# A change to a kernel

A Trainium2 kernel in raw Bass. Each change is traced through the code before it is run; then its result is given, and at the end why.

## The inputs

From the reference program:

~~~python
kernel_name = 'mk_gps_d2_gnn_r8_1495c2'
~~~

The reference program's inputs, by name, type and shape:

~~~text
x: float32 [6250, 256]
src: int32 [200000]
dst: int32 [200000]
edge_type_8: int32 [200000]
node_type_4: int32 [6250]
L0_gnn_k_linears: float32 [4, 256, 256]
L0_gnn_q_linears: float32 [4, 256, 256]
L0_gnn_v_linears: float32 [4, 256, 256]
L0_gnn_a_linears: float32 [4, 256, 256]
L0_gnn_relation_att: float32 [8, 4, 64, 64]
L0_gnn_relation_msg: float32 [8, 4, 64, 64]
L0_gnn_relation_pri: float32 [8, 4]
L0_gnn_skip: float32 [4]
L0_mix_Wqkv: float32 [1536, 256]
L0_mix_Wout: float32 [256, 512]
L0_mix_bout: float32 [256]
L0_ffn_attention_mask: float32 [8, 1, 1, 512]
L0_ffn_wr: float32 [256, 1]
L0_ffn_br: float32 [1]
L0_ffn_w1: float32 [256, 1024]
L0_ffn_b1: float32 [1024]
L0_ffn_w2: float32 [1024, 256]
L0_ffn_b2: float32 [256]
L1_gnn_W1: float32 [256, 64]
L1_gnn_b1: float32 [64]
L1_gnn_g1: float32 [64]
L1_gnn_be1: float32 [64]
L1_gnn_W2: float32 [64, 2]
L1_gnn_b2: float32 [2]
L1_gnn_g2: float32 [2]
L1_gnn_be2: float32 [2]
L1_gnn_Wd: float32 [2, 256]
L1_gnn_bd: float32 [256]
L1_mix_w_norm1: float32 [256]
L1_mix_w_qkv: float32 [256, 768]
L1_mix_w_out: float32 [256, 256]
L1_mix_b_out: float32 [256]
L1_mix_w_norm2: float32 [256]
L1_ffn_Wr: float32 [256, 8]
L1_ffn_br: float32 [8]
L1_ffn_W1: float32 [8, 256, 256]
L1_ffn_b1: float32 [8, 256]
L1_ffn_g1: float32 [8, 256]
L1_ffn_be1: float32 [8, 256]
L1_ffn_m1: float32 [8, 256]
L1_ffn_v1: float32 [8, 256]
L1_ffn_W2: float32 [8, 256, 256]
L1_ffn_b2: float32 [8, 256]
L1_ffn_g2: float32 [8, 256]
L1_ffn_be2: float32 [8, 256]
L1_ffn_m2: float32 [8, 256]
L1_ffn_v2: float32 [8, 256]
L1_ffn_Wo: float32 [8, 256, 256]
L1_ffn_bo: float32 [8, 256]
~~~

## The kernel

This version passes the check below. Parts that the changes do not touch are left out, as marked.

~~~python
from contextlib import ExitStack
import numpy as np
import concourse.bass as bass
from concourse import mybir
F32 = mybir.dt.float32
I32 = mybir.dt.int32
U32 = mybir.dt.uint32
ALU = mybir.AluOpType
ACT = mybir.ActivationFunctionType
AX = mybir.AxisListType
P = 128
N = 6250
# ... lines 13 to 15 left out
NP = NT * P
NB = 50
BW = 126
RB = 13
T = RB * P
G = 8
GROUPS = 208
FULL = E // P
REST = E - FULL * P
NEG = -1.0e30
R, H, DK = 8, 4, 64
C_CNT, C_LAST, C_M, C_EX, C_V = 0, 1, 2, 6, 10
CW = C_V + D
class Chain:
    def __init__(self, eng, sem):
        self.eng, self.sem, self.n, self.base = eng, sem, 0, 0
# ... lines 32 to 41 left out
        self.outer, self.per = self.n, per
# ... lines 43 to 48 left out
def wait_after(eng, sems, i, s, back=0, per=1, less=0):
    j = s - back
    count = (i + j // len(sems) + 1) * per - less
    if not (isinstance(count, int) and count <= 0):
        eng.wait_ge(sems[j % len(sems)], count)
def wait_count(eng, sem, count):
    if not (isinstance(count, int) and count <= 0):
        eng.wait_ge(sem, count)
def in_turns(eng, groups, slots, parts, peeled=1):
    most = max(ahead for ahead, _ in parts)
    least = min(ahead for ahead, _ in parts)
    assert most <= slots and least >= -slots and groups % slots == 0
    def written_out(turns):
        for k in turns:
            for ahead, part in parts:
                if 0 <= k + ahead < groups:
                    part((k + ahead) // slots, (k + ahead) % slots)
    written_out(range(-most, peeled * slots))
    with eng.Fori(peeled, groups // slots - 1) as i:
        for s in range(slots):
            for ahead, part in parts:
                part(i + (s + ahead) // slots, (s + ahead) % slots)
    written_out(range(groups - slots, groups - least))
def index_tables(nc, sem, bank, c, dram, src, dst, etype):
    with ExitStack() as ctx:
        def sbt(name, shape, dt=F32):
            return ctx.enter_context(nc.sbuf_tensor(name, shape, dt))
        raw = sbt("raw_edges", [P, 4, RB, P], I32)
        prev_i = sbt("prev_i", [P, RB], I32)
# ... lines 78 to 86 left out
        wide, wide_i = sbt("block_steps", [P, NB]), sbt("block_steps_i", [P, NB], I32)
        first = sbt("first_step", [P, NB])
# ... lines 89 to 94 left out
        slot_i = sbt("carry_slot_i", [P, 1], I32)
        tile_f = sbt("tile_f", [P, RB])
        tile_i = sbt("tile_i", [P, RB], I32)
        blk = sbt("blk", [P, RB])
        blk_i = sbt("blk_i", [P, RB], I32)
# ... lines 100 to 106 left out
        cols = sbt("cols_s", [P, T // G, 3, G], F32)
        ends = sbt("ends_s", [P, T // G, 2, G], F32)
        loaded, filled, dve, tabled, counted, spread = (sem(x) for x in (
            "edges_loaded", "edges_filled", "index_chain", "tile_rows_written", "tiles_counted", "tile_counts_spread"))
        ready, gathered, turned, copied, stored = (sem(x) for x in (
# ... lines 112 to 116 left out
        def _(sp):
            sp.wait_ge(filled, 3)
            for n, (a, off) in enumerate(((dst, 0), (dst, 1), (src, 0), (etype, 0))):
                sp.dma_start(raw[:, n, 0:12, :], a[off:off + 12 * P * P].rearrange("(b p j) -> p b j", p=P, j=P)).then_inc(loaded, 16)
                rows = FULL - 12 * P
                sp.dma_start(raw[0:rows, n, 12, :],
                             a[off + 12 * P * P:off + FULL * P].rearrange("(p j) -> p j", j=P)).then_inc(loaded, 16)
                sp.dma_start(raw[rows:rows + 1, n, 12, 0:REST - off],
                             a[FULL * P + off:E].rearrange("(a j) -> a j", a=1)).then_inc(loaded, 16)
            last = dst[0:FULL * P].rearrange("(t j) -> t j", j=P)[:, P - 1:P]
            sp.dma_start(prev_i[1:P, 0:1], last[0:P - 1, :], allow_slow_non_contiguous=True).then_inc(loaded, 16)
            for b in range(1, RB):
                rows = min(P, FULL - (b * P - 1))
                sp.dma_start(prev_i[0:rows, b:b + 1], last[b * P - 1:b * P - 1 + rows, :],
                             allow_slow_non_contiguous=True).then_inc(loaded, 16)
# ... lines 132 to 140 left out
            sp.dma_start(dram["blocks"].rearrange("(b p) -> p b", p=P), blk_i[:], allow_slow_non_contiguous=True).then_inc(stored, 16)
            sp.wait_ge(copied, RB)
            sp.dma_start(dram["cols"].rearrange("p k c g -> p (k c g)"),
                         cols[:].rearrange("p k c g -> p (k c g)")).then_inc(stored, 16)
# ... lines 145 to 148 left out
        def _(v):
# ... lines 150 to 153 left out
            v.wait_ge(loaded, 16 * (12 + RB))
# ... lines 155 to 176 left out
            ch.link(v.tensor_scalar(last[:], bank[0][:, 0:NB], -1.0, float(T - 1), ALU.mult, ALU.add))
# ... lines 178 to 183 left out
            ch.link(v.tensor_tensor_scan(first[:], wide[:], c["zero"][:, 0:NB], 0.0, ALU.add, ALU.add))
            ch.link(v.tensor_tensor(first[:], first[:], wide[:], ALU.subtract))
            ch.done(v.memset(shift[:, 0:1], 0.0))
            ch.done(v.tensor_tensor(shift[:, 1:NB], last[:, 0:NB - 1], first[:, 1:NB], ALU.subtract))
# ... lines 188 to 190 left out
            ch.done(v.tensor_tensor(cmp[:], first[:, 1:NB].unsqueeze(1).broadcast_to([P, RB, NB - 1]),
# ... lines 192 to 204 left out
            ch.link(v.tensor_scalar(final[:], tile_f[:], -1.0, float(T - 1), ALU.mult, ALU.add))
# ... lines 206 to 214 left out
            v.wait_ge(gathered, 16 * RB)
# ... lines 216 to 229 left out
            for b in range(RB):
                v.wait_ge(turned, b + 1)
                k0, k1 = b * P // G, (b + 1) * P // G
                for x in range(5):
                    o = (ends if x % 2 else cols)[:, k0:k1, x // 2, :]
                    if x < 2:
                        o = o.bitcast(I32)
# ... lines 237 to 241 left out
        def _(g):
            g.wait_ge(ready, 1)
            g.wait_ge(tabled, 16)
            for b in range(RB):
                g.indirect_dma_start(out=st[:, b, :, :].rearrange("p c j -> p (c j)"), out_offset=None,
                                     in_=dram["tile_rows"],
                                     in_offset=bass.IndirectOffsetOnAxis(ap=tile_i[:, b:b + 1].bitcast(U32), axis=0)
                                     ).then_inc(gathered, 16)
        @block.tensor
        def _(t):
# ... lines 252 to 254 left out
            t.wait_ge(gathered, 16 * RB)
            t.wait_ge(inblock, 1)
            for b in range(RB):
# ... lines 258 to 261 left out
                ins.then_inc(turned, 1)
def constants(nc, sb, sem):
    ident = sb("ident", [P, P])
    iota_i = sb("iota_i", [P, P], I32)
    iota = sb("iota", [P, P])
    pcol_i = sb("pcol_i", [P, 1], I32)
    pcol = sb("pcol", [P, 1])
    tile_no_i = sb("tile_no_i", [P, RB], I32)
# ... lines 270 to 294 left out
def layernorm_turned(nc, sem, name, bank, c, x_dram, xt, xn_dram=None):
    with ExitStack() as ctx:
        def sbt(nm, shape, dt=F32):
            return ctx.enter_context(nc.sbuf_tensor(f"{name}_{nm}", shape, dt))
# ... lines 299 to 308 left out
        x_in, stats_made, var_ready, sd_ready, rs_ready, xn_ready, turned, taken, stored = (
            pair(n) for n in ("x_in", "stats", "var", "sd", "rs", "xn", "turned", "taken", "stored"))
# ... lines 311 to 313 left out
        rows = x_dram.rearrange("(g t p) d -> g p t d", p=P, t=LT)
        @block.sync
        def _(sp):
            with sp.Fori(0, groups // 2) as i:
                for s in range(2):
                    sp.wait_ge(xn_ready[s], i * LT)
                    sp.dma_start(x[:, s], rows[bass.ds(i * 2 + s, 1)].rearrange("g p t d -> (g p) t d")
                                 ).then_inc(x_in[s], 16)
        @block.gpsimd
        def _(g):
            if xn_dram is not None:
                out = xn_dram.rearrange("(g t p) d -> g p t d", p=P, t=LT)
                with g.Fori(0, groups // 2) as i:
# ... lines 327 to 333 left out
        def _(v):
# ... lines 335 to 343 left out
            def normalise(i, s):
# ... lines 345 to 347 left out
                wait_after(v, turned, i, s, 2)
# ... lines 349 to 353 left out
            def take(i, s):
                wait_after(v, turned, i, s)
# ... lines 356 to 363 left out
            in_turns(v, groups, 2, ((0, normalise), (1, statistics), (-1, take)))
        @block.scalar
        def _(a):
            a.wait_ge(eps_ready, 1)
            with a.Fori(0, groups // 2) as i:
# ... lines 369 to 373 left out
        def _(t):
            with t.Fori(0, groups // 2) as i:
                for s in range(2):
# ... lines 377 to 382 left out
                    ins.then_inc(turned[s], 1)
def edge_node_tables(nc, sem, bank, c, xt, w, dram):
    with ExitStack() as ctx:
        def sbt(nm, shape, dt=F32):
            return ctx.enter_context(nc.sbuf_tensor(f"tb_{nm}", shape, dt))
# ... lines 388 to 395 left out
        types = sbt("types", [P, 2, P], I32)
# ... lines 397 to 412 left out
        def _(sp):
# ... lines 414 to 427 left out
            with sp.Fori(0, NT // 2) as i:
# ... lines 429 to 433 left out
        def _(g):
            def store(i, s):
# ... lines 436 to 442 left out
            in_turns(g, NT, 2, ((0, store),))
# ... lines 444 to 447 left out
        def _(v):
# ... lines 449 to 452 left out
            for cc in range(2):
                for half in range(2):
                    b = cc * 2 + half
                    v.wait_ge(w_turned, b + 1)
                    rr = slice(half * 4, half * 4 + 4)
# ... lines 458 to 485 left out
            in_turns(v, NT, 2, ((1, take_kv), (2, masked_rows), (0, low)))
        @block.scalar
        def _(a):
            def take_q(i, s):
                wait_after(a, q_made, i, s)
                wait_after(a, q_stored, i, s, 2, per=16)
                a.activation(q[:, s, :], bank[0][:, 0:D], ACT.Copy).then_inc(q_taken[s], 1)
            def high(i, s):
                wait_after(a, stored, i, s, 2, per=16)
                for n in range(4):
                    wait_after(a, table_made, i, s, per=8, less=6 - 2 * n)
                    kind, cc = n // 2, n % 2
                    a.activation(tab[:, s, 4:8, kind * D + cc * P:kind * D + cc * P + P],
                                 bank[2 + (2 * n + 1) % 6][:].rearrange("p (r n) -> p r n", r=4), ACT.Copy
                                 ).then_inc(high_taken[s], 1)
            in_turns(a, NT, 2, ((1, take_q), (0, high)))
        @block.tensor
        def _(t):
# ... lines 504 to 526 left out
                wait_after(t, kv_taken, i, s)
                for m in range(8):
                    n, half = m // 2, m % 2
                    kind, cc = n // 2, n % 2
                    taken = (low_taken, high_taken)[half]
                    if m < 6:
                        wait_after(t, taken, i, s, 1, per=4)
                    else:
                        wait_after(t, taken, i, s, per=4, less=3)
                    t.matmul(bank[2 + m % 6][:], kv[:, s, kind, cc, :],
                             rt[:, cc, kind, half * 4:half * 4 + 4, :].rearrange("p r n -> p (r n)"),
                             start=True, stop=True).then_inc(table_made[s], 1)
            in_turns(t, NT, 2, ((1, project), (0, relate)))
SLOTS = 4
KC = D - C_V
PACK = G // 2
BITS = 6
def blocks_of(eng, packed, k):
    word = eng.value_load(packed[0:1, bass.ds(k, 1)], min_val=0, max_val=2 ** (PACK * BITS) - 1)
    return [((word >> (n * BITS)) & (2 ** BITS - 1)).with_bounds(min_val=0, max_val=NB - 1) for n in range(PACK)]
def pack_blocks(v, ch, blocks, packed_f, packed):
    four = blocks[:].rearrange("p (m n) -> p m n", n=PACK)
    ch.link(v.tensor_copy(packed_f[:], four[:, :, PACK - 1]))
    for n in range(PACK - 2, -1, -1):
# ... lines 551 to 556 stand in the diff
        def slots(nm):
            return [sem(f"ae_{nm}{s}") for s in range(SLOTS)]
# ... lines 559 to 565 stand in the diff
        ohs = sbt("edge_hot", [P, G, P])
        sc = sbt("scores", [P, SLOTS, G * H])
        fwd = sbt("fwd", [G * H, P])
# ... lines 569 to 610 stand in the diff
            sp.wait_ge(acc_stored, 32)
        @block.gpsimd
        def _(g):
            def gather(i, s, n):
                g.indirect_dma_start(out=kv[:, s, n, :], out_offset=None, in_=dram["table"],
                                     in_offset=bass.IndirectOffsetOnAxis(ap=index[:, s, n:n + 1].bitcast(U32), axis=0)
# ... lines 617 to 628 stand in the diff
                            wait_alone(g, gate)
                        gather(i, s, n)
        @block.vector
        def _(v):
            def turn(i, s, scores, rest, adds):
                iz, sz = i + (s + 1) // SLOTS, (s + 1) % SLOTS
                ia, sa = i + (s - 1) // SLOTS, (s - 1) % SLOTS
                if adds:
                    ka = ia * SLOTS + sa
                    at = blocks_of(v, packed, ka)
                def add(n):
                    if not adds:
                        return
                    v.wait_ge(sum_copied, ka * PACK + n + 1)
                    if n or not isinstance(ka, int) or ka:
                        v.wait_ge(sum_added, ka * PACK + n)
                    o = acc[:, bass.ds(at[n], 1), :].rearrange("p b n -> p (b n)")
                    v.tensor_tensor(o, o, step_sums[:, n, :], ALU.add).then_inc(sum_added, 1)
                if scores:
                    wait_after(v, gathered, iz, sz, per=16 * G)
                    wait_after(v, expanded, iz, sz)
                    k_ = kv[:, sz, :, 0:D]
                    v.tensor_tensor(k_, k_, psum[:, 0:4, :].rearrange("p b (t d) -> p (b t) d", d=D),
# ... lines 652 to 658 stand in the diff
                add(0)
                if rest:
                    wait_after(v, swept, i, s, per=2, less=1)
                    v.tensor_tensor_scan(mx[:, ::-1], mk[:, s, 1:P + 1][:, ::-1], fwd[:, ::-1], NEG, ALU.add, ALU.max
                                         ).then_inc(swept[s], 1)
                add(1)
                if rest:
                    wait_after(v, swept, i, s, per=2)
                    v.tensor_tensor(diff[:], st, mx[:], ALU.subtract).then_inc(maxed[s], 1)
                if scores:
                    wait_after(v, multiplied, iz, sz)
                    wait_after(v, turned, iz, sz, SLOTS)
                    v.tensor_reduce(sc[:, sz, :], kv[:, sz, :, 0:D].rearrange("p g (h d) -> p g h d", d=DK), AX.X, ALU.add
                                    ).then_inc(scored[sz], 1)
                add(2)
                if rest:
                    wait_after(v, back, i, s)
                    v.tensor_tensor(kv[:, s, :, KC + C_M:KC + C_EX],
                                    bank[6][:, P:P + G * H].rearrange("p (g h) -> p g h", h=H),
                                    col[:, s, 1, :].unsqueeze(2).broadcast_to([P, G, H]), ALU.mult).then_inc(weighted[s], 1)
                add(3)
                if rest:
                    wait_after(v, exps, i, s)
                    vv = kv[:, s, :, D:2 * D].rearrange("p g (h d) -> p g h d", h=H)
                    v.tensor_tensor(vv, vv, kv[:, s, :, KC + C_EX:KC + C_V].unsqueeze(3).broadcast_to([P, G, H, DK]),
                                    ALU.mult).then_inc(weighted[s], 1)
            ch = Chain(v, pack_chain)
            v.tensor_scalar(less_p[:], c["pcol"][:], -1.0, None, ALU.mult).then_inc(place_ready, 1)
# ... lines 687 to 693 stand in the diff
            with v.Fori(1, ITER - 1) as i:
                for s in range(SLOTS):
                    turn(i, s, True, True, True)
            for s in range(SLOTS):
                turn(ITER - 1, s, s + 1 < SLOTS, True, True)
            turn(ITER, 0, False, False, True)
        @block.scalar
        def _(a):
            def copy(i, s):
                k = i * SLOTS + s
                if not isinstance(k, int) or k:
                    a.wait_ge(sum_added, k * PACK)
                    a.wait_ge(carry_stored, k * 16)
                for n in range(PACK):
                    a.wait_ge(sum_made, k * PACK + n + 1)
                    a.activation(step_sums[:, n, :], bank[4 + n % 2][:, 0:CW], ACT.Copy).then_inc(sum_copied, 1)
            def exponents(i, s):
                wait_after(a, back, i, s)
                a.activation(kv[:, s, :, KC + C_EX:KC + C_V], bank[7][:, 0:G * H].rearrange("p (g h) -> p g h", h=H),
                             ACT.Exp).then_inc(exps[s], 1)
            def store(i, s):
                k = i * SLOTS + s
                a.wait_ge(sum_copied, k * PACK + PACK)
                a.dma_start(dram["carry"][bass.ds(k * G, G)].rearrange("(m x) n -> x m n", x=2), step_sums[BW:P, :, :]
# ... lines 718 to 735 stand in the diff
                wait_after(a, node_hot, i, s, per=2, less=1)
# ... lines 737 to 743 stand in the diff
            at = []
            def look_up(i, s):
                at[:] = [t.snap(x) for x in blocks_of(t, packed, i * SLOTS + s)]
            def expand(i, s):
                wait_after(t, node_hot, i, s, per=2)
                wait_after(t, multiplied, i, s, 1)
                for n in range(G):
                    ins = t.matmul(bank[n // 2][:, (n % 2) * D:(n % 2 + 1) * D], oht[:, s, n * P:(n + 1) * P],
                                   qb[:, bass.ds(at[n // 2], 1), :].rearrange("p b d -> p (b d)"), start=True, stop=True)
                ins.then_inc(expanded[s], 1)
            def turn(i, s):
                wait_after(t, scored, i, s)
                wait_after(t, maxed, i, s, 1)
                wait_after(t, weighted, i, s, 1, per=2, less=1)
                t.transpose(bank[6][0:G * H, 0:P], sc[:, s, :], c["ident"][:]).then_inc(turned[s], 1)
            def turn_back(i, s):
                wait_after(t, maxed, i, s)
                wait_after(t, exps, i, s, 1)
                wait_alone(t, t_gate)
                t.transpose(bank[7][:, 0:G * H], diff[:], c["ident"][0:G * H, 0:G * H])
                t.transpose(bank[6][:, P:P + G * H], mx[:], c["ident"][0:G * H, 0:G * H]).then_inc(back[s], 1)
            def total(i, s):
                k = i * SLOTS + s
                wait_after(t, marked, i, s, per=2)
                wait_after(t, edge_hot, i, s)
                wait_after(t, exps, i, s)
                wait_after(t, weighted, i, s, per=2)
                for n in range(G):
                    m = n // 2
                    if n % 2 == 0 and (not isinstance(k, int) or k * PACK + m > 1):
# ... lines 774 to 779 left out
            t.wait_ge(packed_ready, 1)
            in_turns(t, GROUPS, SLOTS, ((2, look_up), (0, turn), (-1, total), (0, turn_back), (2, expand)))
BIG = float(1 << 24)
TOP = NB * BW - 1
def merge_carried(nc, sem, psum, bank, c, dram, xt_kept, xt):
    with ExitStack() as ctx:
        def sbt(nm, shape, dt=F32):
            return ctx.enter_context(nc.sbuf_tensor(f"mc_{nm}", shape, dt))
# ... lines 788 to 791 left out
        gi, si = sbt("gi", [P, 1], I32), sbt("si", [P, 1], I32)
# ... lines 793 to 797 left out
        (rows_in, keys_in, zeroed, zstored, dve, indexed, node_in, merged, scattered, tri_made) = (
            sem(f"mc_{n}") for n in ("rows_in", "keys_in", "zeroed", "zstored", "dve", "indexed", "node_in", "merged",
# ... lines 800 to 805 left out
        assert T == GROUPS * G
        @block.sync
        def _(sp):
# ... lines 809 to 813 left out
            with sp.Fori(0, RB) as b:
                sp.wait_ge(merged, b)
                sp.dma_start(row[:], dram["carry"][bass.ds(b * P, P), :]).then_inc(rows_in, 16)
# ... lines 817 to 822 left out
        def _(g):
# ... lines 824 to 828 left out
            with g.Fori(0, RB) as b:
# ... lines 830 to 841 left out
        def _(v):
            ch = Chain(v, dve)
            v.wait_ge(tri_made, 2)
            with v.Fori(0, RB) as b:
# ... lines 846 to 858 left out
                v.wait_ge(rows_in, b * 16 + 16)
# ... lines 860 to 894 left out
        def _(a):
            with a.Fori(0, RB) as b:
# ... lines 897 to 901 left out
        def _(t):
            with t.Fori(0, RB) as b:
# ... lines 904 to 915 left out
def mix0_matrix(nc, sem, psum, bank, c, xt, wqkv, wout, wmix, xt_kept):
    INNER = MH * DK
    with ExitStack() as ctx:
        def sbt(nm, shape, dt=F32):
            return ctx.enter_context(nc.sbuf_tensor(f"m0_{nm}", shape, dt))
# ... lines 921 to 936 left out
        w_in, turned, taken, eps_ready, dve, xs_ready, projected, centred, squared, var_ready, sd_ready = sems(
            "w_in", "turned", "taken", "eps_ready", "dve", "xs_ready", "projected", "centred", "squared", "var_ready", "sd_ready")
# ... lines 939 to 950 left out
        def _(t):
            t.wait_ge(w_in, 32)
            for n in range(4):
# ... lines 954 to 956 left out
                ins.then_inc(turned, 1)
            for n in range(2):
# ... lines 959 to 961 left out
                ins.then_inc(turned, 1)
# ... lines 963 to 979 left out
            in_turns(t, NT, 2, ((2, project), (0, add)))
# ... lines 981 to 991 left out
        def _(a):
            a.wait_ge(eps_ready, 1)
            with a.Fori(0, NI) as i:
# ... lines 995 to 999 left out
        def _(g):
            def copy(i, s):
# ... lines 1002 to 1009 left out
            in_turns(g, NT, 2, ((2, copy), (1, square)))
        @block.vector
        def _(v):
            ch = Chain(v, dve)
            v.memset(eps[:], EPS_IN).then_inc(eps_ready, 1)
            for n in range(4):
                v.wait_ge(turned, n + 1)
                v.tensor_copy(wt[:, :, n * 2 * P:(n + 1) * 2 * P].rearrange("p c (f n) -> p f c n", f=2),
                              bank[n].rearrange("p (f c n) -> p f c n", f=2, c=2)).then_inc(taken, 1)
            for n in range(2):
                v.wait_ge(turned, 5 + n)
# ... lines 1021 to 1044 left out
            in_turns(v, NT, 2, ((0, variance), (1, centre), (0, norm)))
# ... lines 1046 to 1058 left out
def after_attention(nc, sem, psum, bank, c, xt, wmix, w, dram, x_in, x_out, dinv):
    with ExitStack() as ctx:
        def sbt(nm, shape, dt=F32):
            return ctx.enter_context(nc.sbuf_tensor(f"aa_{nm}", shape, dt))
        def sems(*names):
            return (sem(f"aa_{n}") for n in names)
        S = 5
# ... lines 1066 to 1069 left out
        types = sbt("types", [P, S, P], I32)
        mask = sbt("mask", [P, S, 4, P])
        rows = sbt("rows", [P, S, CW])
# ... lines 1073 to 1080 left out
        w_in, sg_ready, wa_ready, loaded, agg_ready, turned, aggt_ready, am_ready, xs_ready, made, out_ready, stored = sems(
            "w_in", "sg_ready", "wa_ready", "loaded", "agg_ready", "turned", "aggt_ready", "am_ready", "xs_ready",
# ... lines 1083 to 1088 left out
        def _(sp):
# ... lines 1090 to 1093 left out
            def load(i, s):
                k = i * S + s
                wait_count(sp, out_ready, k - S + 1)
                sp.dma_start(rows[:, s, :], dram["sums"][bass.ds(k * P, P), :]).then_inc(slot_in[s], 16)
# ... lines 1098 to 1100 left out
            in_turns(sp, NT, S, ((0, load),))
        @block.gpsimd
        def _(g):
            def copy(i, s):
# ... lines 1105 to 1107 left out
            def store(i, s):
# ... lines 1109 to 1111 left out
            in_turns(g, NT, S, ((2, copy), (0, store)))
# ... lines 1113 to 1115 left out
        def _(a):
            a.wait_ge(w_in, 64)
            a.activation(sg[:], skip[:], ACT.Sigmoid).then_inc(sg_ready, 1)
            def take(i, s):
                k = i * S + s
                wait_count(a, turned, k + 1)
                wait_count(a, am_ready, k - S + 1)
                a.activation(aggt[:, s, :], bank[s][:, 0:D], ACT.Copy).then_inc(aggt_ready, 1)
            in_turns(a, NT, S, ((0, take),))
# ... lines 1125 to 1127 left out
        def _(v):
# ... lines 1129 to 1133 left out
            def divide(i, s):
# ... lines 1135 to 1137 left out
                wait_count(v, turned, k - S + 1)
                v.tensor_scalar(den[:, s, :], rows[:, s, C_EX:C_V], 1e-30, None, ALU.max).then_inc(dve, 1)
# ... lines 1140 to 1143 left out
                v.tensor_copy(cnt[:, bass.ds(k, 1)], rows[:, s, 0:1]).then_inc(dve, 1)
                wait_count(v, dve, 4 * k + 4)
                v.tensor_tensor(agg[:, s].rearrange("p (h d) -> p h d", h=H),
                                rows[:, s, C_V:CW].rearrange("p (h d) -> p h d", h=H),
# ... lines 1148 to 1164 left out
            in_turns(v, NT, S, ((2, divide), (1, by_type), (1, residual), (0, finish)))
# ... lines 1166 to 1172 left out
        def _(t):
            t.wait_ge(wa_ready, 1)
            def turn(i, s):
# ... lines 1176 to 1179 left out
                t.transpose(bank[s][:, P:D], agg[:, s, P:D], c["ident"][:]).then_inc(turned, 1)
# ... lines 1181 to 1190 left out
            in_turns(t, NT, S, ((2, turn), (1, product)))
# ... lines 1192 to 1195 left out
def routed_ffn(nc, sem, psum, bank, c, xt, w, dram, x_in, xn_in, x_out):
# ... lines 1197 to 1199 left out
    with ExitStack() as ctx:
        def sbt(nm, shape, dt=F32):
            return ctx.enter_context(nc.sbuf_tensor(f"rf_{nm}", shape, dt))
# ... lines 1203 to 1208 left out
        tile_i = sbt("node_i", [P, NT], I32)
# ... lines 1210 to 1217 left out
        before, tot, coef, more = sbt("before", [P, NT]), sbt("tot", [P, NT]), sbt("coef", [P, NT]), sbt("more", [P, 1])
        ht = sbt("ht", [P, 2, FC, 2 * P])
        y = sbt("y", [P, NT, D])
        S = 5
        xr, xn, o = (sbt(n, [P, S, D]) for n in ("xr", "xn", "o"))
        router_in, w1_in, w2_in, scored, dve, iota_made, tri_made = sems(
# ... lines 1224 to 1257 left out
        def _(t):
# ... lines 1259 to 1288 left out
            ins.then_inc(scored, 1)
# ... lines 1290 to 1315 left out
        def _(v):
# ... lines 1317 to 1321 left out
            v.wait_ge(scored, 1)
# ... lines 1323 to 1417 left out
def layernorm_first_product(nc, sem, bank, c, x_dram, xt, xn_dram, w1, y_dram, dinv, rs1):
    with ExitStack() as ctx:
        def sbt(nm, shape, dt=F32):
            return ctx.enter_context(nc.sbuf_tensor(f"lp_{nm}", shape, dt))
# ... lines 1422 to 1435 left out
        x_in, stats_made, var_ready, sd_ready, rs_ready, xn_ready, turned, taken, stored = (
# ... lines 1437 to 1441 left out
        rows = x_dram.rearrange("(g t p) d -> g p t d", p=P, t=LT)
        @block.sync
        def _(sp):
            sp.dma_start(wf[:], w1.rearrange("(c p) n -> p c n", p=P)).then_inc(w_in, 16)
            def load(i, s):
                wait_after(sp, xn_ready, i, s, 2, per=LT)
                sp.dma_start(x[:, s], rows[i * 2 + s]).then_inc(x_in[s], 16)
            spelled_out(groups, 2, ((0, load),))
        @block.gpsimd
        def _(g):
            out = xn_dram.rearrange("(g t p) d -> g p t d", p=P, t=LT)
            y_out = y_dram.rearrange("(g t p) d -> g p t d", p=P, t=LT)
            def store(i, s):
# ... lines 1455 to 1464 left out
        def _(v):
# ... lines 1466 to 1474 left out
            def normalise(i, s):
# ... lines 1476 to 1478 left out
                wait_after(v, turned, i, s, 2)
# ... lines 1480 to 1484 left out
            def take(i, s):
                wait_after(v, turned, i, s)
                first = (i * 2 + s) * LT * P
# ... lines 1488 to 1527 left out
        def _(t):
            t.wait_ge(w_in, 16)
            def turn(i, s):
# ... lines 1531 to 1536 left out
                ins.then_inc(turned[s], 1)
# ... lines 1538 to 1547 left out
def gcn_edges_and_mix1(nc, sem, psum, bank, c, dram, table, out, xt, w, xn_in, x_in, r_out, rs1):
    W = HID
    S = 4
    TURNS = GROUPS // 2
    with ExitStack() as ctx:
        def sbt(nm, shape, dt=F32):
            return ctx.enter_context(nc.sbuf_tensor(f"g1_{nm}", shape, dt))
        def sems(*names):
            return (sem(f"g1_{n}") for n in names)
        def slots(nm):
            return [sem(f"g1_{nm}{s}") for s in range(S)]
# ... lines 1559 to 1563 left out
        index = sbt("index", [P, S, G], I32)
        place = sbt("place", [P, S, G])
        hot = sbt("hot", [P, S, G, P])
        step_sums = sbt("step_sums", [P, S, PACK, W])
        blocks = sbt("blocks", [1, T // 2], I32)
        packed_f, packed = sbt("packed_f", [1, T // G]), sbt("packed", [1, T // G], I32)
# ... lines 1570 to 1588 left out
        first_ends_in, ends_in, index_ready, place_ready = sems("first_ends_in", "ends_in", "index_ready", "place_ready")
        gathered, hot_made, made, copied = (slots(n) for n in ("gathered", "hot_made", "made", "copied"))
# ... lines 1591 to 1600 left out
        def run(eng, edges, first, second, between=None):
# ... lines 1602 to 1611 left out
        def _(sp):
# ... lines 1613 to 1623 left out
            sp.wait_ge(added, GROUPS * PACK)
# ... lines 1625 to 1630 left out
        def _(g):
            def gather(i, m):
                g.wait_ge(index_ready, i * S + m + 1)
                wait_count(g, made[m], i)
                wait_alone(g, gate)
                for n in range(G):
                    g.indirect_dma_start(out=row[:, m, n, :], out_offset=None, in_=table,
                                         in_offset=bass.IndirectOffsetOnAxis(
                                             ap=index[:, m, n:n + 1].bitcast(U32), axis=0)).then_inc(gathered[m], 16)
# ... lines 1640 to 1646 left out
        def _(t):
            def sums(i, s):
                for ii, m in groups_of(i, s):
                    t.wait_ge(hot_made[m], ii + 1)
                    t.wait_ge(gathered[m], ii * 16 * G + 16 * G)
# ... lines 1652 to 1700 left out
        def _(a):
            def columns_of(k, m):
                a.activation(index[:, m, :], ends[:, bass.ds(k, 1), 0, :].rearrange("p k g -> p (k g)").bitcast(I32), ACT.Copy
                             ).then_inc(index_ready, 1)
# ... lines 1705 to 1710 left out
            def copy(i, s):
                for ii, m in groups_of(i, s):
                    if not isinstance(ii, int) or ii + 1 < GROUPS // S:
                        a.wait_ge(gathered[m], ii * 16 * G + 16 * G)
# ... lines 1715 to 1720 left out
            def columns(i, s):
                k = i * 2 + s
                wait_count(a, projected, k - 1)
                a.activation(xs[:, s], xt[:, :, bass.ds(k * P, P)], ACT.Copy).then_inc(xs_ready, 1)
# ... lines 1725 to 1737 left out
            def store(i, s):
# ... lines 1739 to 1741 left out
            def take(i, s):
# ... lines 1743 to 1745 left out
                a.activation(qt[:, s], bank[4 + 3 * s][:, 0:D], ACT.Copy).then_inc(qt_ready, 1)
# ... lines 1747 to 1759 left out
        def _(v):
# ... lines 1761 to 1781 left out
            def back(i, s):
                for ii, m in groups_of(i, s):
                    k = ii * S + m
                    at = blocks_of(v, packed, k)
                    v.wait_ge(copied[m], ii + 1)
                    for n in range(PACK):
                        wait_count(v, added, k * PACK + n)
                        o_ = acc[:, bass.ds(at[n], 1), :].rearrange("p b n -> p (b n)")
                        v.tensor_tensor(o_, o_, step_sums[:, m, n, :], ALU.add).then_inc(added, 1)
# ... lines 1791 to 1858 left out
        def sbt(nm, shape, dt=F32):
            return ctx.enter_context(nc.sbuf_tensor(f"{name}_{nm}", shape, dt))
# ... lines 1861 to 1933 left out
def layernorm_with_graph(nc, sem, name, bank, c, r_dram, zn, w_graph, xt, x_out):
    with ExitStack() as ctx:
        def sbt(nm, shape, dt=F32):
            return ctx.enter_context(nc.sbuf_tensor(f"{name}_{nm}", shape, dt))
# ... lines 1938 to 1948 left out
        stats_made, var_ready, sd_ready, rs_ready, xn_ready, turned, taken = (
# ... lines 1950 to 1953 left out
        rows = r_dram.rearrange("(g t p) d -> g p t d", p=P, t=LT)
        out = x_out.rearrange("(g t p) d -> g p t d", p=P, t=LT)
        @block.sync
        def _(sp):
            for n in range(2):
                sp.dma_start(vec[:, n, :], w_graph[n].unsqueeze(0).broadcast_to([P, D])).then_inc(w_in, 16)
            def load(i, s):
# ... lines 1961 to 1963 left out
                sp.dma_start(x[:, k % 3], rows[k]).then_inc(x_in[k % 3], 16)
            spelled_out(groups, 2, ((0, load),))
        @block.gpsimd
        def _(g):
            def store(i, s):
# ... lines 1969 to 1975 left out
        def _(v):
# ... lines 1977 to 1995 left out
            def normalise(i, s):
# ... lines 1997 to 2000 left out
                wait_after(v, turned, i, s, 2)
# ... lines 2002 to 2008 left out
        def _(a):
# ... lines 2010 to 2014 left out
            def take(i, s):
                wait_after(a, turned, i, s)
                first = (i * 2 + s) * LT * P
                for cc in range(2):
                    for n in range(3):
                        w = min(2, LT - 2 * n)
                        a.activation(xt[:, cc, first + 2 * n * P:first + (2 * n + w) * P].rearrange("p (t n) -> p t n", n=P),
                                     bank[3 * s + n][:, 0:w * D].rearrange("p (t c n) -> p t c n", c=2, n=P)[:, :, cc, :],
                                     ACT.Copy).then_inc(taken[s], 1)
            spelled_out(groups, 2, ((0, root), (-2, take)))
        @block.tensor
        def _(t):
            def turn(i, s):
# ... lines 2028 to 2033 left out
                ins.then_inc(turned[s], 1)
            spelled_out(groups, 2, ((0, turn),))
def gcn_edges_narrow(nc, sem, psum, bank, c, dram, zt, sums):
    W = 2
    S = 2
    groups = -(-(FULL + 1) // (G * S)) * S
    with ExitStack() as ctx:
        def sbt(nm, shape, dt=F32):
            return ctx.enter_context(nc.sbuf_tensor(f"gn_{nm}", shape, dt))
        def slots(nm):
            return [sem(f"gn_{nm}{s}") for s in range(S)]
# ... lines 2045 to 2047 left out
        tiles, places = sbt("tiles", [P, RB, 2, P]), sbt("places", [P, RB, 2, P])
        cols = sbt("cols", [P, 3, T])
# ... lines 2050 to 2055 left out
        less_p = sbt("less_partition", [P, 1])
        ends_in, chain, split, turned, kept, low_stored, less_ready, ready, summed = (
            sem(f"gn_{n}") for n in ("ends_in", "chain", "split", "turned", "kept", "low_stored", "less_ready", "ready",
# ... lines 2059 to 2064 left out
        def _(sp):
# ... lines 2066 to 2068 left out
            sp.dma_start(dram["low"].rearrange("(b p) j -> p b j", p=P), places[:, :, 1, :]).then_inc(low_stored, 16)
# ... lines 2070 to 2076 left out
        def _(a):
            a.wait_ge(less_ready, 1)
            def hot(i, s):
                wait_after(a, row_in, i, s, per=16)
                a.activation(row[:, s, :], row[:, s, :], ACT.Square, bias=less_p[:]).then_inc(row_hot[s], 1)
# ... lines 2082 to 2091 left out
        def _(g):
            g.wait_ge(ready, 1)
            def distance(i, s):
                wait_after(g, spread_made, i, s, S)
                first = (i * S + s) * G
# ... lines 2097 to 2102 left out
        def _(t):
            t.wait_ge(split, 1)
            for b in range(RB):
# ... lines 2106 to 2109 left out
                ins.then_inc(turned, 1)
# ... lines 2111 to 2131 left out
        def _(v):
            ch = Chain(v, chain)
            v.tensor_scalar(less_p[:], c["pcol"][:], -1.0, None, ALU.mult).then_inc(less_ready, 1)
# ... lines 2135 to 2140 left out
            for b in range(RB):
                v.wait_ge(turned, b + 1)
# ... lines 2143 to 2146 left out
            def choose(i, s):
                first = (i * S + s) * G
# ... lines 2149 to 2171 left out
def expert_mixture(nc, sem, psum, bank, c, xt, w, x_in, out):
    with ExitStack() as ctx:
        def sbt(nm, shape, dt=F32):
            return ctx.enter_context(nc.sbuf_tensor(f"em_{nm}", shape, dt))
# ... lines 2176 to 2196 left out
        rows = x_in.rearrange("(t p) d -> p t d", p=P)
        ROW_LAST = N - (NT - 2) * P
        @block.sync
        def _(sp):
# ... lines 2201 to 2210 left out
            with sp.Fori(0, NI) as i:
                sp.wait_ge(started, i * 2)
                sp.dma_start(x[:], rows[:, bass.ds(i * 2, 2), :]).then_inc(x_in_sem, 16)
# ... lines 2214 to 2364 left out
def stage(build, nc, *args):
    taken = []
    def sem(name):
        taken.append(nc.alloc_semaphore(name=name))
        return taken[-1]
# ... lines 2370 to 2373 left out
def graph_network(nc, args, out):
# ... lines 2375 to 2380 left out
    dram = dict(
        tile_rows=scratch("tile_rows", (T, 5 * P)), rel_rows=scratch("rel_rows", (T, P)),
        mask=scratch("run_ends", (T, H, P + 1)), keys=scratch("carry_keys", (T,)), blocks=scratch("step_blocks", (T,), I32),
        cols=scratch("edge_columns", (P, T // G, 3, G)), ends=scratch("edge_ends", (P, T // G, 2, G)), table=scratch("edge_table", (R * NP, 2 * D)),
# ... lines 2385 to 2440 left out
~~~

## The check

Each version is built for the chip and then run in the instruction-level simulator with its race detector on. The run must end, and the outputs must be finite and agree with the reference within bounds. A version can fail by a data race, a semaphore race, a deadlock, NaN or inf, wrong values, a read of memory that it has not written, or a refusal by the build. The simulator fills memory that was never written with NaN and refuses most reads of bytes that still belong to an earlier tile.

## Change 1, to the kernel above

~~~diff
--- before.py
+++ after.py
@@ -551,6 +551,7 @@
         ch.link(v.scalar_tensor_tensor(packed_f[:], packed_f[:], float(2 ** BITS), four[:, :, n], ALU.mult, ALU.add))
     ch.link(v.tensor_copy(packed[:], packed_f[:]))
 def attention_edges(nc, sem, psum, bank, c, dram):
+    CHUNK = 16
     with ExitStack() as ctx:
         def sbt(nm, shape, dt=F32):
             return ctx.enter_context(nc.sbuf_tensor(f"ae_{nm}", shape, dt))
@@ -559,7 +560,8 @@
         qb = sbt("q", [P, NB, D])
         acc = sbt("acc", [P, NB, CW])
         kv = sbt("kv", [P, SLOTS, G, 2 * D])
-        index = sbt("index", [P, SLOTS, G])
+        chunk = sbt("chunk", [P, 2 * CHUNK, 3, G])
+        index = sbt("index", [P, SLOTS, G], I32)
         col = sbt("col", [P, SLOTS, 2, G])
         mk = sbt("mask", [G * H, SLOTS, P + 1])
         oht = sbt("node_hot", [P, SLOTS, G * P])
@@ -569,42 +571,53 @@
         mx = sbt("max", [G * H, P])
         diff = sbt("diff", [G * H, P])
         step_sums = sbt("step_sums", [P, PACK, CW])
-        blocks = sbt("blocks", [1, T // 2], I32)
-        packed_f, packed = sbt("packed_f", [1, T // G]), sbt("packed", [1, T // G], I32)
+        blocks = step_sums[0:1].rearrange("p m n -> p (m n)")[:, 0:T // 2].bitcast(I32)
+        packed_f = step_sums[0:1].rearrange("p m n -> p (m n)")[:, T // 2:T // 2 + T // G]
+        packed = sbt("packed", [1, T // G], I32)
         less_p = sbt("less_partition", [P, 1])
         q_in, blocks_in, cleared, place_ready = (sem(f"ae_{n}") for n in ("q_in", "blocks_in", "cleared", "place_ready"))
         pack_chain, packed_ready = sem("ae_pack_chain"), sem("ae_packed_ready")
-        index_in, rows_in, loaded, gathered, node_hot, expanded, scored, turned = (
-            slots(n) for n in ("index_in", "rows_in", "loaded", "gathered", "node_hot", "expanded", "scored", "turned"))
+        rows_in, loaded, gathered, node_hot, expanded, scored, turned = (
+            slots(n) for n in ("rows_in", "loaded", "gathered", "node_hot", "expanded", "scored", "turned"))
         maxed, back, exps, weighted, edge_hot, marked = (
             slots(n) for n in ("maxed", "back", "exps", "weighted", "edge_hot", "marked"))
         multiplied, swept, edge_far = slots("multiplied"), slots("swept"), slots("edge_far")
         sum_made, sum_added, sum_copied = (sem(f"ae_{n}") for n in ("sum_made", "sum_added", "sum_copied"))
         carry_stored, acc_stored, gate = sem("ae_carry_stored"), sem("ae_acc_stored"), sem("ae_gate")
         t_gate = sem("ae_tensor_gate")
+        chunk_in, index_ready, col_ready = (sem(f"ae_{n}") for n in ("chunk_in", "index_ready", "col_ready"))
         block = ctx.enter_context(nc.Block())
         ITER = GROUPS // SLOTS
         @block.sync
         def _(sp):
-            sp.dma_start(blocks[:], dram["blocks"].rearrange("(m x) -> m x", x=2)[:, 0:1].rearrange("m x -> x m"),
+            sp.dma_start(blocks, dram["blocks"].rearrange("(m x) -> m x", x=2)[:, 0:1].rearrange("m x -> x m"),
                          allow_slow_non_contiguous=True).then_inc(blocks_in, 16)
             for b in range(NB):
                 sp.dma_start(qb[:, b, :], dram["q"][b * BW:b * BW + P, :]).then_inc(q_in, 16)
-            with sp.Fori(0, ITER) as i:
+            def chunk_load(n):
+                sp.dma_start(chunk[:, (n % 2) * CHUNK:(n % 2 + 1) * CHUNK].rearrange("p k c g -> p (k c g)"),
+                             dram["cols"][:, n * CHUNK:(n + 1) * CHUNK].rearrange("p k c g -> p (k c g)")
+                             ).then_inc(chunk_in, 16)
+            def rows(i):
                 for s in range(SLOTS):
                     k = i * SLOTS + s
-                    sp.wait_ge(gathered[s], i * 16 * G)
-                    sp.dma_start(index[:, s], dram["cols"][:, bass.ds(k, 1), 0].rearrange("p k g -> p (k g)")
-                                 ).then_inc(index_in[s], 16)
-                    sp.wait_ge(expanded[s], i)
+                    wait_count(sp, expanded[s], i)
                     sp.dma_start(oht[:, s, :], dram["rel_rows"][bass.ds(k * G, G)].rearrange("g n -> (g n)")
                                  .unsqueeze(0).broadcast_to([P, G * P])).then_inc(rows_in[s], 16)
-                    sp.wait_ge(weighted[s], i * 2)
-                    sp.wait_ge(edge_hot[s], i)
-                    sp.dma_start(col[:, s], dram["cols"][:, bass.ds(k, 1), 1:3].rearrange("p k c g -> p (k c) g")
-                                 ).then_inc(loaded[s], 16)
+                    wait_count(sp, weighted[s], i * 2)
                     sp.dma_start(mk[:, s, :], dram["mask"][bass.ds(k * G, G)].rearrange("g h n -> (g h) n")
                                  ).then_inc(loaded[s], 16)
+            chunk_load(0)
+            for n in range(GROUPS // CHUNK):
+                first = n * CHUNK // SLOTS
+                rows(first)
+                if n + 1 < GROUPS // CHUNK:
+                    sp.wait_ge(chunk_in, 16 * n + 16)
+                    wait_count(sp, col_ready, CHUNK * n)
+                    wait_count(sp, index_ready, CHUNK * n)
+                    chunk_load(n + 1)
+                with sp.Fori(first + 1, first + CHUNK // SLOTS) as i:
+                    rows(i)
             sp.wait_ge(sum_added, GROUPS * PACK)
             for a, b in ((0, 112), (112, BW)):
                 sp.dma_start(dram["sums"][0:NB * BW].rearrange("(b p) n -> p b n", p=BW)[a:b], acc[a:b]).then_inc(acc_stored, 16)
@@ -617,12 +630,12 @@
                                      ).then_inc(gathered[s], 16)
             g.memset(acc[:], 0.0).then_inc(cleared, 1)
             for s in range(SLOTS):
-                g.wait_ge(index_in[s], 16)
+                g.wait_ge(index_ready, s + 1)
                 for n in range(G):
                     gather(0, s, n)
             with g.Fori(1, ITER) as i:
                 for s in range(SLOTS):
-                    g.wait_ge(index_in[s], i * 16 + 16)
+                    g.wait_ge(index_ready, i * SLOTS + s + 1)
                     for n in range(G):
                         if n % 2 == 0:
                             g.wait_ge(sum_made, ((i - 1) * SLOTS + s) * PACK + n // 2 + 1)
@@ -652,7 +665,8 @@
                                     ALU.mult).then_inc(multiplied[sz], 1)
                 if rest:
                     wait_after(v, turned, i, s)
-                    wait_after(v, loaded, i, s, per=32)
+                    v.wait_ge(col_ready, i * SLOTS + s + 1)
+                    wait_after(v, loaded, i, s, per=16)
                     wait_after(v, back, i, s, 1)
                     st = bank[6][0:G * H, 0:P]
                     v.tensor_tensor_scan(fwd[:], mk[:, s, 0:P], st, NEG, ALU.add, ALU.max).then_inc(swept[s], 1)
@@ -687,7 +701,7 @@
             v.wait_ge(cleared, 1)
             v.wait_ge(blocks_in, 16)
             pack_blocks(v, ch, blocks, packed_f, packed)
-            v.tensor_copy(packed_f[:, 0:1], packed_f[:, 0:1]).then_inc(packed_ready, 1)
+            v.tensor_copy(diff[0:1, 0:1], packed_f[:, 0:1]).then_inc(packed_ready, 1)
             turn(-1, SLOTS - 1, True, False, False)
             for s in range(SLOTS):
                 turn(0, s, True, True, s > 0)
@@ -718,18 +732,33 @@
                             ).then_inc(carry_stored, 16)
             def mark(i, s):
                 wait_after(a, scored, i, s)
-                wait_after(a, loaded, i, s, per=32)
+                a.wait_ge(col_ready, i * SLOTS + s + 1)
                 a.activation(kv[:, s, :, KC + C_LAST], col[:, s, 1, :], ACT.Copy).then_inc(marked[s], 1)
                 a.activation(kv[:, s, :, KC + C_CNT], c["ones"][:, 0:G], ACT.Copy).then_inc(marked[s], 1)
             def places(i, s):
                 k = i * SLOTS + s
-                wait_after(a, loaded, i, s, per=32)
+                a.wait_ge(col_ready, k + 1)
                 wait_count(a, sum_made, k * PACK)
                 for n in range(G):
                     a.activation(ohs[:, n, :], c["iota"][:], ACT.Square, bias=col[:, s, 0, n:n + 1], scale=-1.0
                                  ).then_inc(edge_far[s], 1)
                 wait_after(a, edge_far, i, s, per=G)
                 a.activation(ohs[:], ohs[:], ACT.Relu, bias=c["ones"][:, 0:1], scale=-1.0).then_inc(edge_hot[s], 1)
+            def in_chunk(k, c):
+                at = k % (2 * CHUNK) if isinstance(k, int) else (k & (2 * CHUNK - 1)).with_bounds(min_val=0, max_val=2 * CHUNK - 1)
+                return chunk[:, bass.ds(at, 1), c, :].rearrange("p k c g -> p (k c) g")
+            def indices(i, s):
+                k = i * SLOTS + s
+                a.wait_ge(chunk_in, (k // CHUNK + 1) * 16 if isinstance(k, int) else ((k >> 4) + 1) * 16)
+                wait_after(a, gathered, i, s, SLOTS, per=16 * G)
+                a.activation(index[:, s, :], in_chunk(k, slice(0, 1)).rearrange("p c g -> p (c g)").bitcast(I32), ACT.Copy
+                             ).then_inc(index_ready, 1)
+            def columns(i, s):
+                k = i * SLOTS + s
+                a.wait_ge(index_ready, k + 1)
+                wait_after(a, weighted, i, s, SLOTS, per=2)
+                wait_after(a, edge_hot, i, s, SLOTS)
+                a.activation(col[:, s], in_chunk(k, slice(1, 3)), ACT.Copy).then_inc(col_ready, 1)
             def nodes(i, s):
                 wait_after(a, rows_in, i, s, per=16)
                 a.activation(oht[:, s, :], oht[:, s, :], ACT.Square, bias=less_p[:]).then_inc(node_hot[s], 1)
@@ -737,7 +766,7 @@
                 a.activation(oht[:, s, :], oht[:, s, :], ACT.Relu, bias=c["ones"][:, 0:1], scale=-1.0
                              ).then_inc(node_hot[s], 1)
             a.wait_ge(place_ready, 1)
-            in_turns(a, GROUPS, SLOTS, ((-1, copy), (0, exponents), (-1, store), (0, places), (1, mark), (3, nodes)))
+            in_turns(a, GROUPS, SLOTS, ((-1, copy), (0, exponents), (-1, store), (0, places), (1, columns), (1, mark), (4, indices), (3, nodes)))
             a.wait_ge(carry_stored, GROUPS * 16)
         @block.tensor
         def _(t):
~~~

### Trace

1. The diff, hunk by hunk.
 - `CHUNK = 16` is added.
 - `chunk` [P, 32, 3, 8] is added, and `index` becomes I32.
 - `blocks` and `packed_f` become views of row 0 of `step_sums`. `index_in[4]` goes; `chunk_in`, `index_ready` and `col_ready` come.
 - SP: per-group `index` and `col` loads are replaced by 13 chunk loads. `rows(i)` keeps the `oht` and `mk` loads, and `loaded` falls to 16 per trip.
 - GpSimd waits on `index_ready` instead of `index_in`.
 - Vector waits on `col_ready` plus `loaded` per=16. The op that raises `packed_ready` now writes `diff[0:1, 0:1]`.
 - ACT: `indices` (ahead 4) and `columns` (ahead 1) are new, and `mark` and `places` wait on `col_ready`.

2. Space and views. `chunk` costs 32*3*8*4 = 3072 bytes per partition. The removed `blocks` (832*4 = 3328) and `packed_f` (208*4 = 832) give back 4160, so the total shrinks by 1088. `CW = C_V + D` = 10 + 256 = 266, as D is 256 by two 128-column halves, so a `step_sums` row holds 4*266 = 1064 words. `blocks` takes words 0 to 831 and `packed_f` 832 to 1039; both fit and are disjoint. `four` sees 208 x 4. Semaphores: four removed, three added.

3. Can ACT's first write of `step_sums` hit the packing? `copy(0,0)` waits `sum_made` >= 1. TensorE raises that only after `t.wait_ge(packed_ready, 1)`, and `packed_ready` is raised by `v.tensor_copy(diff[0:1, 0:1], packed_f[:, 0:1])`, the last reader of the view. The reads of `blocks` lie earlier in the linked chain, which ends with the copy into `packed`. The DMA into `blocks` is covered by `v.wait_ge(blocks_in, 16)`. After packing, `blocks_of` reads only `packed`, which is still its own tensor. The chain closes it.

4. Does the stray write to `diff` matter? The next write is the subtract in `turn(0,0)`, after the wait on `turned[0]`. TensorE raises `turned` only past `packed_ready`, so the two writes are ordered by semaphores. `turn_back` reads `diff` only after `maxed`, so the stray value is never read. `packed_f[:, 0:1]` was written by the packing.

5. SP chunk arithmetic. 208/16 = 13 chunks, with `first` = 4n. n=0: `chunk_load(0)`, `rows(0)`, wait `chunk_in` >= 16, zero counts skipped, `chunk_load(1)`, then trips 1 to 3. n=6: `rows(24)`, waits `chunk_in` >= 112, `col_ready` and `index_ready` >= 96, then chunk 7 goes into half 1, which held chunk 5 (groups 80 to 95). Both readers have then finished groups 0 to 95. n=12: `rows(48)`, no load, trips 49 to 51. All 52 trips are covered once. The destination is 384 contiguous floats per partition.

6. Can two chunk loads fill one another's count? The Trainium skill's DMA page warns that two DMAs in flight on one semaphore can satisfy an earlier wait. Here `sp.wait_ge(chunk_in, 16 * n + 16)` stands before `chunk_load(n + 1)`, so at most one is in flight. `loaded[s]`: the next mask load waits `weighted[s]` >= 2i, after Vector's wait on the previous load. `rows_in[s]` keeps its `expanded[s]` wait.

7. ACT schedule. The part list has most = 4, and `most <= slots` holds. Prologue k = -4..3 runs `indices` for groups 0..7. The loop i = 1..50 runs `indices(i+1, s)`, groups 8..207. The tail skips them. `columns`: groups 0..4 in the prologue, 5..204 in the loop, 205..207 in the tail. Each runs once in order, so the single counters mean k+1. Group 207 waits `chunk_in` >= 208 = 13*16. The register form `((k >> 4) + 1) * 16` gives the same; at k=16 it is 32.

8. Chunk indexing and dtype. `k & 31` puts group 16n+j at half n%2, row j, matching `(n % 2) * CHUNK`. Slice(0,1) gives [P,1,8], then [P,8] as I32; slice(1,3) gives [P,2,8], the shape of `col[:, s]`. The parameter `c` hides the dictionary only inside `in_chunk`. `cols` column 0 holds I32 bits (`if x < 2: o = o.bitcast(I32)`), so an int-to-int Copy preserves the number. ScalarE computes in fp32; indices into the table stay below R*NP, about 50 thousand, far below 2^24. `columns_of` in the narrower edge stage uses the same kind of operand.

9. `index` reuse. `wait_after(a, gathered, i, s, SLOTS, per=16 * G)`: j = s-4, j//4 = -1, so the count is i*128. For group 4 (i=1, s=0) it waits 128, all eight gathers of group 0. The gather of group 4 then waits `index_ready` >= 5. The eight gathers share one semaphore, but every wait is for the full multiple of 128, and the next eight start only after it is reached. No early fill is possible.

10. `col` reuse. `columns(i,s)` waits `weighted[s]` >= 2i and `edge_hot[s]` >= i. Readers of the old contents are Vector's first `weighted` multiply, ACT's eight Squares in `places` and ACT's `mark`. The first lies before the second `weighted` increment, the Squares lie before `edge_hot` behind the `edge_far` wait, and `mark` precedes that `edge_hot` Relu on ACT's strict FIFO queue. New readers wait `col_ready` >= k+1: Vector, `places` and `mark` all have that line. `columns` follows `indices` of its own group, whose `chunk_in` wait covers the chunk.

11. Start-up deadlock? k=-4: `indices(0)` needs only chunk 0. k=-3 and -2: indices 1 and 2, nodes 0 and 1. k=-1: `columns(0)`, then `mark(0)` waits `scored[0]`, which needs the gathers of group 0 (index ready at k=-4) and `expanded(0)` (nodes at k=-3). Then `indices(3)` releases gather 3. GpSimd's wait for index 4 comes after gathers 0 to 2 are issued, so `scored[0]` does not depend on it.

12. Steady state. At step k, `columns(k+1)` needs `weighted` of group k-3, whose exponents ran three steps earlier, and `places(k-3)`, also past. `indices(k+4)` needs the gathers of k, which `exponents(k)` already implies through scoring. Vector's `turn(k)` waits `col_ready` >= k+1, made at ACT step k-1 before `mark(k)`; nothing before it in that step needs Vector's `turn(k)`. No cycle.

13. The chunk boundary. `indices(16n+16)` runs at ACT step 16n+12 and needs chunk n+1. SP must have passed `rows(4n)` (last wait: `weighted` of group 16n-1), `col_ready` >= 16n (ACT step 16n-2) and `index_ready` >= 16n (step 16n-5). All lie behind. Conversely `nodes(16n+4)`, at step 16n+1, needs SP past the chunk waits, which is met the same way.

14. The mask. `mk` is written after `weighted[s]` >= 2i; both scans over it precede that increment, and `wait_after(v, loaded, i, s, per=16)` now matches one load per trip. `Chain` and `wait_alone` are left out in part and are not changed.

15. Weighing. No fault emerges from the counts, lifetimes, shapes or space. The riskiest new access is the chunk load over the half two chunks back, closed by `wait_count(sp, col_ready, CHUNK * n)` with its `index_ready` twin. The remaining doubt is how the builder lowers `k & 31` and `k >> 4` on a loop expression in ACT. The forecast is that the version passes.

Verdict before the run: it passes the check (chance of passing: 88 in 100).

### Result

The version passed the check. It also gave the right result on a Trainium2 chip.

## Why change 1 passed

A near version failed with a data race:

~~~text
RaceCondition: Single-core race (core 0)
READ(ae_less_partition) without proper synchronization with prior op WRITE(ae_less_partition) which is DVE instruction #1054, but this READ is only synchronized with DVE instructions through #1048.
Prior Instruction I-3565 : DVE TensorCopy wait:S[ae_pack_chain]>=5 out=[dt.float32@ae_less_partition_set:[[1, 1], [1, 1]]] in=[dt.float32@ae_less_partition_set:[[1, 1], [1, 1]]]  update:S[ae_packed_ready]++1
[cut]
~~~

From that version to this one:

~~~diff
--- before.py
+++ after.py
@@ -610,4 +610,6 @@
             chunk_load(0)
             for n in range(GROUPS // CHUNK):
+                first = n * CHUNK // SLOTS
+                rows(first)
                 if n + 1 < GROUPS // CHUNK:
                     sp.wait_ge(chunk_in, 16 * n + 16)
@@ -615,7 +617,5 @@
                     wait_count(sp, index_ready, CHUNK * n)
                     chunk_load(n + 1)
-                if n == 0:
-                    rows(0)
-                with sp.Fori(max(1, n * CHUNK // SLOTS), (n + 1) * CHUNK // SLOTS) as i:
+                with sp.Fori(first + 1, first + CHUNK // SLOTS) as i:
                     rows(i)
             sp.wait_ge(sum_added, GROUPS * PACK)
@@ -702,5 +702,5 @@
             v.wait_ge(blocks_in, 16)
             pack_blocks(v, ch, blocks, packed_f, packed)
-            v.tensor_copy(less_p[0:1], less_p[0:1]).then_inc(packed_ready, 1)
+            v.tensor_copy(diff[0:1, 0:1], packed_f[:, 0:1]).then_inc(packed_ready, 1)
             turn(-1, SLOTS - 1, True, False, False)
             for s in range(SLOTS):
~~~

Two places could easily break. First, the op that raises `packed_ready`. ACT passes `place_ready` once, then `nodes` reads `less_p` as a Square bias, and nothing orders its first such reads, before `mark(0)` waits for `scored`, with later Vector work on `less_p`. The near version's `v.tensor_copy(less_p[0:1], less_p[0:1])` rewrote it there. The message gives the rule: the read is synchronized with DVE only through #1048, while the write is #1054 (I-3565). The reader is cut off; it is likely the Square in `nodes`. This version writes `diff[0:1, 0:1]` instead. The next writer and the readers of `diff` come behind `turned` and `maxed`, and TensorE raises `turned` only after `packed_ready`. Reading `packed_f` there keeps its last read covered by `packed_ready`, so ACT's `copy` cannot overwrite the view early.

Second, SP's order at a chunk boundary. `rows(first)` stands before the wait for `col_ready` >= CHUNK * n. For n=1 that wait needs `columns(15)`, at ACT step 14, while `nodes(16)` at step 13 needs the rows of group 16. With the wait ahead of those rows, as in the near version, SP and ACT would wait on each other. This follows from the code; no run shows it, since the race was reported there.

The trace in hindsight. Steps 3 and 4 decided the `packed_ready` line and step 13 the chunk boundary; Two gaps remain. Step 4 clears `diff` but never asks about `less_p`, the tensor raced on in the near version. Step 13 tests `nodes(16n+4)` at step 16n+1, not the tight case: `nodes(16n)` at step 16n-3, before `columns(16n-1)` at step 16n-2, which `rows(first)` makes safe. The pass settles step 15's doubt about lowering `k & 31` and `k >> 4`. `Chain` and `wait_alone` rested on left-out lines.

To carry over. When a signalling op gets a new scratch target, check that no engine already released by an earlier semaphore reads it with nothing to order that read with the new write. When a producer loads in chunks, check that its wait for old readers stands after the rows those readers need to advance.
